# Moving the last attention layer's value copy from ScalarE to VectorE, splitting the third layer's norm into two stages, and reordering the stage schedule

A Trainium2 kernel in raw Bass, reviewed for correctness before it was run.

## The reference

~~~python
import numpy as np
import jax
import jax.numpy as jnp
def _softmax(x, axis=-1):
    return jax.nn.softmax(x, axis=axis)
def _gelu(x):
    return jax.nn.gelu(x, approximate=True)
def _silu(x):
    return jax.nn.silu(x)
def _sigmoid(x):
    return jax.nn.sigmoid(x)
def _layernorm(x, axis=-1, eps=1e-05):
    m = jnp.mean(x, axis=axis, keepdims=True)
    v = jnp.var(x, axis=axis, keepdims=True)
    return (x - m) / jnp.sqrt(v + eps)
def _scatter_add(tgt, idx, src, axis=0):
    return tgt.at[idx].add(src)
def _segment_sum(src, seg, n):
    return jax.ops.segment_sum(src, seg, n)
kernel_name = 'mk_adj_resnorm_d4_adj_r2_5505fa'
def setup_inputs(seed: int=0):
    np.random.seed(seed)
    _w = jnp.asarray
    def _rec_inputs():
        import jax
        import jax.numpy as jnp
        _gk = jax.random.key(seed)
        x = -0.0002928 + 1 * jax.random.normal(jax.random.fold_in(_gk, 1), (32, 256, 256), jnp.float32)
        _a = jax.random.bernoulli(jax.random.fold_in(_gk, 2), 0.0625, (32, 256, 256))
        _a = jnp.logical_or(_a, jnp.swapaxes(_a, -1, -2))
        _a = jnp.logical_or(_a, jnp.eye(256, dtype=bool))
        adj = _a
        return (x, adj)
    x, adj = _rec_inputs()
    def _L0_gnn_setup():
        import jax, jax.numpy as jnp
        import numpy as np
        QUERY_DIM = 256
        HEADS = 4
        DIM_HEAD = 64
        INNER = HEADS * DIM_HEAD
        B, N = (4, 1024)
        key = jax.random.key(seed)
        ks = jax.random.split(key, 6)
        s = 1.0 / np.sqrt(QUERY_DIM)
        x = jax.random.normal(ks[0], (B, N, QUERY_DIM), dtype=jnp.float32)
        adjacency_mask = jax.random.randint(ks[1], (B, N, N), 0, 2) > 0
        Wq = jax.random.normal(ks[2], (QUERY_DIM, INNER), dtype=jnp.float32) * s
        Wk = jax.random.normal(ks[3], (QUERY_DIM, INNER), dtype=jnp.float32) * s
        Wv = jax.random.normal(ks[4], (QUERY_DIM, INNER), dtype=jnp.float32) * s
        Wo = jax.random.normal(ks[5], (INNER, QUERY_DIM), dtype=jnp.float32) * (1.0 / np.sqrt(INNER))
        bo = jnp.zeros((QUERY_DIM,), dtype=jnp.float32)
        return {'x': x, 'adjacency_mask': adjacency_mask, 'Wq': Wq, 'Wk': Wk, 'Wv': Wv, 'Wo': Wo, 'bo': bo}
    _L0_gnn_all = _L0_gnn_setup()
    _L0_gnn_in = {k: v for k, v in _L0_gnn_all.items() if k in ('Wq', 'Wk', 'Wv', 'Wo', 'bo')}
    del _L0_gnn_all
    def _L1_gnn_setup():
        import jax, jax.numpy as jnp
        import numpy as np
        B, N, IN, OUT, H = (16, 512, 256, 256, 4)
        key = jax.random.key(seed)
        ks = jax.random.split(key, 10)
        s = 0.03
        return {'h': jax.random.normal(ks[0], (B, N, IN), jnp.float32), 'adj': jax.random.randint(ks[1], (B, N, N), 0, 2) > 0, 'W': jax.random.normal(ks[2], (H, OUT, IN), jnp.float32) * s, 'bW': jax.random.normal(ks[3], (H, OUT), jnp.float32) * s, 'attn': jax.random.normal(ks[4], (H, OUT, OUT), jnp.float32) * s, 'A_w': jax.random.normal(ks[5], (OUT, OUT * H), jnp.float32) * s, 'fc_w': jax.random.normal(ks[6], (OUT, IN), jnp.float32) * s, 'g1_w': jax.random.normal(ks[7], (OUT, OUT), jnp.float32) * s, 'g2_w': jax.random.normal(ks[8], (OUT, OUT), jnp.float32) * s, 'gbias': jax.random.normal(ks[9], (OUT,), jnp.float32) * s}
    _L1_gnn_all = _L1_gnn_setup()
    _L1_gnn_in = {k: v for k, v in _L1_gnn_all.items() if k in ('W', 'bW', 'attn', 'A_w', 'fc_w', 'g1_w', 'g2_w', 'gbias')}
    del _L1_gnn_all
    def _L2_gnn_setup():
        import jax, jax.numpy as jnp
        import numpy as np
        HEAD_NUM = 8
        THRESHOLD = 0.1
        NEG = -10000000000.0
        COS_EPS = 1e-08
        B, S, D = (8, 512, 256)
        D_OUT = 256
        key = jax.random.key(seed)
        ks = jax.random.split(key, 12)
        embs = jax.random.normal(ks[0], (B, S, D), dtype=jnp.float32)
        lengths = jax.random.randint(ks[1], (B,), S // 2, S + 1)
        pad = jnp.arange(S)[None, :] >= lengths[:, None]
        score_mask = pad[:, :, None] | pad[:, None, :]
        sc = 1.0 / np.sqrt(D)
        mk = lambda k, shp: jax.random.normal(k, shp, dtype=jnp.float32) * sc
        return {'embs': embs, 'score_mask': score_mask, 'map_w': mk(ks[2], (D, D)), 'map_b': jnp.zeros((D,), jnp.float32), 'q_w': mk(ks[3], (D, D)), 'q_b': jnp.zeros((D,), jnp.float32), 'k_w': mk(ks[4], (D, D)), 'k_b': jnp.zeros((D,), jnp.float32), 'gcn_map_w': mk(ks[5], (D_OUT, D)), 'gcn_map_b': jnp.zeros((D_OUT,), jnp.float32), 'gcn_W': jax.random.normal(ks[6], (D_OUT // HEAD_NUM, D_OUT // HEAD_NUM), dtype=jnp.float32) * (1.0 / np.sqrt(D_OUT // HEAD_NUM))}
    _L2_gnn_all = _L2_gnn_setup()
    _L2_gnn_in = {k: v for k, v in _L2_gnn_all.items() if k in ('map_w', 'map_b', 'q_w', 'q_b', 'k_w', 'k_b', 'gcn_map_w', 'gcn_map_b', 'gcn_W')}
    del _L2_gnn_all
    def _L3_gnn_setup():
        import jax, jax.numpy as jnp
        import numpy as np
        QUERY_DIM = 256
        HEADS = 4
        DIM_HEAD = 64
        INNER = HEADS * DIM_HEAD
        B, N = (4, 1024)
        key = jax.random.key(seed)
        ks = jax.random.split(key, 6)
        s = 1.0 / np.sqrt(QUERY_DIM)
        x = jax.random.normal(ks[0], (B, N, QUERY_DIM), dtype=jnp.float32)
        adjacency_mask = jax.random.randint(ks[1], (B, N, N), 0, 2) > 0
        Wq = jax.random.normal(ks[2], (QUERY_DIM, INNER), dtype=jnp.float32) * s
        Wk = jax.random.normal(ks[3], (QUERY_DIM, INNER), dtype=jnp.float32) * s
        Wv = jax.random.normal(ks[4], (QUERY_DIM, INNER), dtype=jnp.float32) * s
        Wo = jax.random.normal(ks[5], (INNER, QUERY_DIM), dtype=jnp.float32) * (1.0 / np.sqrt(INNER))
        bo = jnp.zeros((QUERY_DIM,), dtype=jnp.float32)
        return {'x': x, 'adjacency_mask': adjacency_mask, 'Wq': Wq, 'Wk': Wk, 'Wv': Wv, 'Wo': Wo, 'bo': bo}
    _L3_gnn_all = _L3_gnn_setup()
    _L3_gnn_in = {k: v for k, v in _L3_gnn_all.items() if k in ('Wq', 'Wk', 'Wv', 'Wo', 'bo')}
    del _L3_gnn_all
    return {'x': x, 'adj': adj, 'L0_gnn_Wq': _L0_gnn_in['Wq'], 'L0_gnn_Wk': _L0_gnn_in['Wk'], 'L0_gnn_Wv': _L0_gnn_in['Wv'], 'L0_gnn_Wo': _L0_gnn_in['Wo'], 'L0_gnn_bo': _L0_gnn_in['bo'], 'L1_gnn_W': _L1_gnn_in['W'], 'L1_gnn_bW': _L1_gnn_in['bW'], 'L1_gnn_attn': _L1_gnn_in['attn'], 'L1_gnn_A_w': _L1_gnn_in['A_w'], 'L1_gnn_fc_w': _L1_gnn_in['fc_w'], 'L1_gnn_g1_w': _L1_gnn_in['g1_w'], 'L1_gnn_g2_w': _L1_gnn_in['g2_w'], 'L1_gnn_gbias': _L1_gnn_in['gbias'], 'L2_gnn_map_w': _L2_gnn_in['map_w'], 'L2_gnn_map_b': _L2_gnn_in['map_b'], 'L2_gnn_q_w': _L2_gnn_in['q_w'], 'L2_gnn_q_b': _L2_gnn_in['q_b'], 'L2_gnn_k_w': _L2_gnn_in['k_w'], 'L2_gnn_k_b': _L2_gnn_in['k_b'], 'L2_gnn_gcn_map_w': _L2_gnn_in['gcn_map_w'], 'L2_gnn_gcn_map_b': _L2_gnn_in['gcn_map_b'], 'L2_gnn_gcn_W': _L2_gnn_in['gcn_W'], 'L3_gnn_Wq': _L3_gnn_in['Wq'], 'L3_gnn_Wk': _L3_gnn_in['Wk'], 'L3_gnn_Wv': _L3_gnn_in['Wv'], 'L3_gnn_Wo': _L3_gnn_in['Wo'], 'L3_gnn_bo': _L3_gnn_in['bo']}
def reference(x, adj, L0_gnn_Wq, L0_gnn_Wk, L0_gnn_Wv, L0_gnn_Wo, L0_gnn_bo, L1_gnn_W, L1_gnn_bW, L1_gnn_attn, L1_gnn_A_w, L1_gnn_fc_w, L1_gnn_g1_w, L1_gnn_g2_w, L1_gnn_gbias, L2_gnn_map_w, L2_gnn_map_b, L2_gnn_q_w, L2_gnn_q_b, L2_gnn_k_w, L2_gnn_k_b, L2_gnn_gcn_map_w, L2_gnn_gcn_map_b, L2_gnn_gcn_W, L3_gnn_Wq, L3_gnn_Wk, L3_gnn_Wv, L3_gnn_Wo, L3_gnn_bo):
    import jax
    import jax.numpy as jnp
    def _L0_gnn_ref(x, adjacency_mask, Wq, Wk, Wv, Wo, bo):
        import jax, jax.numpy as jnp
        import numpy as np
        QUERY_DIM = 256
        HEADS = 4
        DIM_HEAD = 64
        INNER = HEADS * DIM_HEAD
        B, N = (4, 1024)
        scale = DIM_HEAD ** (-0.5)
        def split_heads(t):
            b, n, _ = t.shape
            return t.reshape(b, n, HEADS, DIM_HEAD).transpose(0, 2, 1, 3)
        q = split_heads(x @ Wq)
        k = split_heads(x @ Wk)
        v = split_heads(x @ Wv)
        sim = jnp.einsum('bhid,bhjd->bhij', q, k) * scale
        neg = -jnp.finfo(sim.dtype).max
        sim = jnp.where(adjacency_mask[:, None, :, :], sim, neg)
        attn = jax.nn.softmax(sim, axis=-1)
        out = jnp.einsum('bhij,bhjd->bhid', attn, v)
        out = out.transpose(0, 2, 1, 3).reshape(x.shape[0], x.shape[1], INNER)
        return out @ Wo + bo
    def _L1_gnn_ref(h, adj, W, bW, attn, A_w, fc_w, g1_w, g2_w, gbias):
        import jax, jax.numpy as jnp
        import numpy as np
        B, N, IN, OUT, H = (16, 512, 256, 256, 4)
        Wh = jnp.einsum('bni,hoi->bhno', h, W) + bW[None, :, None, :]
        e = jnp.einsum('bhno,hop->bhnp', Wh, attn)
        scores = jnp.einsum('bhnp,bhmp->bhnm', e, Wh)
        A_mat = jnp.tanh(jnp.where(adj[:, None, :, :], scores, 0.0))
        hp = jax.nn.relu(jnp.einsum('bhnm,bhmo->bhno', A_mat, Wh))
        cat = jnp.transpose(hp, (0, 2, 1, 3)).reshape(hp.shape[0], hp.shape[2], -1)
        ha = cat @ A_w.T
        hf = h @ fc_w.T
        coeff = jax.nn.sigmoid(hf @ g1_w.T + ha @ g2_w.T + gbias)
        return hf * coeff + ha * (1.0 - coeff)
    def _L2_gnn_ref(embs, score_mask, map_w, map_b, q_w, q_b, k_w, k_b, gcn_map_w, gcn_map_b, gcn_W):
        import jax, jax.numpy as jnp
        import numpy as np
        HEAD_NUM = 8
        THRESHOLD = 0.1
        NEG = -10000000000.0
        COS_EPS = 1e-08
        B, S, D = (8, 512, 256)
        D_OUT = 256
        b, s, d = embs.shape
        h, dk = (HEAD_NUM, d // HEAD_NUM)
        sm = score_mask[:, None, :, :]
        keep = (~sm[..., 0:1]).astype(embs.dtype)
        m = embs @ map_w.T + map_b
        sem = m.reshape(b, s, h, dk).transpose(0, 2, 1, 3)
        norm = jnp.maximum(jnp.linalg.norm(sem, axis=-1, keepdims=True), COS_EPS)
        n = sem / norm
        cos = jnp.einsum('bhsd,bhtd->bhst', n, n)
        cos = cos * (~sm).astype(cos.dtype)
        cos_adj = (cos > THRESHOLD).astype(embs.dtype)
        q = (m @ q_w.T + q_b).reshape(b, s, h, dk).transpose(0, 2, 1, 3)
        k = (m @ k_w.T + k_b).reshape(b, s, h, dk).transpose(0, 2, 1, 3)
        scores = jnp.einsum('bhsd,bhtd->bhst', q, k) / jnp.sqrt(jnp.asarray(dk, embs.dtype))
        scores = jnp.where(sm, NEG, scores)
        p_attn = jax.nn.softmax(scores, axis=-1) * keep
        adj = cos_adj * p_attn
        hk = gcn_map_w.shape[0] // h
        sem_h = (embs @ gcn_map_w.T + gcn_map_b).reshape(b, s, h, hk).transpose(2, 0, 1, 3)
        adj_h = adj.transpose(1, 0, 2, 3)
        Ax = jnp.einsum('hbst,hbtd->hbsd', adj_h, sem_h)
        AxW = Ax @ gcn_W.T
        denom = adj_h.sum(-1, keepdims=True) + 1.0
        out = jax.nn.relu(AxW / denom)
        out = out.transpose(1, 2, 0, 3).reshape(b, s, h * hk)
        return out
    def _L3_gnn_ref(x, adjacency_mask, Wq, Wk, Wv, Wo, bo):
        import jax, jax.numpy as jnp
        import numpy as np
        QUERY_DIM = 256
        HEADS = 4
        DIM_HEAD = 64
        INNER = HEADS * DIM_HEAD
        B, N = (4, 1024)
        scale = DIM_HEAD ** (-0.5)
        def split_heads(t):
            b, n, _ = t.shape
            return t.reshape(b, n, HEADS, DIM_HEAD).transpose(0, 2, 1, 3)
        q = split_heads(x @ Wq)
        k = split_heads(x @ Wk)
        v = split_heads(x @ Wv)
        sim = jnp.einsum('bhid,bhjd->bhij', q, k) * scale
        neg = -jnp.finfo(sim.dtype).max
        sim = jnp.where(adjacency_mask[:, None, :, :], sim, neg)
        attn = jax.nn.softmax(sim, axis=-1)
        out = jnp.einsum('bhij,bhjd->bhid', attn, v)
        out = out.transpose(0, 2, 1, 3).reshape(x.shape[0], x.shape[1], INNER)
        return out @ Wo + bo
    x = _layernorm(x + _L0_gnn_ref(x, adj, L0_gnn_Wq, L0_gnn_Wk, L0_gnn_Wv, L0_gnn_Wo, L0_gnn_bo), axis=-1)
    x = _layernorm(x + _L1_gnn_ref(x, adj, L1_gnn_W, L1_gnn_bW, L1_gnn_attn, L1_gnn_A_w, L1_gnn_fc_w, L1_gnn_g1_w, L1_gnn_g2_w, L1_gnn_gbias), axis=-1)
    x = _layernorm(x + _L2_gnn_ref(x, adj, L2_gnn_map_w, L2_gnn_map_b, L2_gnn_q_w, L2_gnn_q_b, L2_gnn_k_w, L2_gnn_k_b, L2_gnn_gcn_map_w, L2_gnn_gcn_map_b, L2_gnn_gcn_W), axis=-1)
    x = _layernorm(x + _L3_gnn_ref(x, adj, L3_gnn_Wq, L3_gnn_Wk, L3_gnn_Wv, L3_gnn_Wo, L3_gnn_bo), axis=-1)
    return x
_drawn_inputs = setup_inputs
def setup_inputs(seed=0):
    import zlib
    import numpy as np
    out = dict(_drawn_inputs(seed))
    spreads = {'L0_gnn_bo': (0.0, 0.1),
     'L2_gnn_map_b': (0.0, 0.788),
     'L2_gnn_q_b': (0.0, 0.8),
     'L2_gnn_k_b': (0.0, 0.8),
     'L2_gnn_gcn_map_b': (0.0, 0.294),
     'L3_gnn_bo': (0.0, 0.1)}
    factors = {'L1_gnn_gbias': 5.95}
    for name, (base, spread) in spreads.items():
        noise = np.random.default_rng([zlib.crc32(name.encode()), seed]).standard_normal(out[name].shape)
        drawn = base * np.exp(spread * noise) if base else spread * noise
        out[name] = jnp.asarray(drawn.astype(out[name].dtype))
    for name, factor in factors.items():
        out[name] = (out[name] * factor).astype(out[name].dtype)
    return out
~~~

## The kernel before

This version passed the check below.

Parts that the change does not touch are left out, as marked.

~~~python
from contextlib import ExitStack
import numpy as np
import concourse.bass as bass
import concourse.mybir as mybir
from concourse.alu_op_type import AluOpType as ALU
ACT = mybir.ActivationFunctionType
AX_X = mybir.AxisListType.X
F32 = mybir.dt.float32
F32R = mybir.dt.float32r
BF16 = mybir.dt.bfloat16
U8 = mybir.dt.uint8
GRAPHS, NODES, DIM = 32, 256, 256
P = 128
T = NODES // P
HA, DHA = 4, 64
HG = 4
HS, DHS = 8, 32
COS_MIN = 0.1
COS_EPS = 1e-8
LN_EPS = 1e-5
MASKED = -3.3e38
MAX_FLOOR = -1e30
BANK = 512
SCHEDULE = [
    ("a_inputs", 0), ("a_x_t", 0), ("d_scores", 2), ("g_mix", 1), ("a_qkv", 0), ("g_norm_out", 1),
    ("d_norm", 2), ("a_scores", 0), ("d_probs_01", 2), ("d_probs_23", 2), ("a_exps", 0), ("a_norm", 0),
    ("d_values", 2), ("d_out", 2), ("b_x_t", 1), ("a_probs_01", 0), ("a_probs_23", 0),
    ("b_project", 1), ("a_values", 0), ("b_unit_t", 1), ("d_norm_out", 2),
    ("b_head_0", 1), ("b_scale_0", 1), ("a_out", 0),
    ("b_head_1", 1), ("b_scale_1", 1),
    ("b_head_2", 1), ("a_sum", 0), ("b_scale_2", 1),
    ("b_head_3", 1), ("a_norm_out", 0), ("b_scale_3", 1), ("g_x_t", 0),
    ("b_head_4", 1), ("b_scale_4", 1), ("g_0", 0),
    ("b_head_5", 1), ("b_scale_5", 1), ("g_1", 0),
    ("b_head_6", 1), ("g_p_0", 0), ("b_scale_6", 1), ("g_2", 0),
    ("b_head_7", 1), ("g_p_1", 0), ("b_scale_7", 1), ("g_3", 0),
    ("b_head_8", 1), ("g_p_2", 0), ("g_4", 0), ("b_head_9", 1), ("g_ha_0", 0), ("g_p_3", 0), ("b_out", 1),
    ("g_ha_1", 0), ("d_x_t", 1), ("g_ha_t", 0), ("d_qkv", 1), ("g_gate", 0),
]
LAG = 2
class Signal:
    def __init__(self, ctx, nc, name, per=1):
        self.sem = ctx.enter_context(nc.semaphore(name))
        self.per = per
    def at(self, g, k=1):
        return g * self.per + k
    def all(self, g):
        return g * self.per + self.per
def apart(eng):
    eng.nop(nofuse=True)
def later(g):
    return not isinstance(g, int) or g > 0
class Names:
    pass
def norm_signals(ctx, nc, name):
    N = Names()
    N.sum = Signal(ctx, nc, f"{name}_sum")
    N.stats = Signal(ctx, nc, f"{name}_stats")
    N.var = Signal(ctx, nc, f"{name}_var")
    N.eps = Signal(ctx, nc, f"{name}_eps")
    N.rstd = Signal(ctx, nc, f"{name}_rstd")
    N.out = Signal(ctx, nc, f"{name}_out")
    return N
def norm_buffers(ctx, nc, N, name, rows):
    N.r = rows
    N.st = ctx.enter_context(nc.sbuf_tensor(f"{name}_st", [P, T, 6], F32))
    N.mv = ctx.enter_context(nc.sbuf_tensor(f"{name}_mv", [P, T, 2], F32))
    N.ve = ctx.enter_context(nc.sbuf_tensor(f"{name}_ve", [P, T], F32))
    N.rs = ctx.enter_context(nc.sbuf_tensor(f"{name}_rs", [P, T], F32))
# ... lines 70 to 91 left out
def attention_layer(ctx, nc, name, banks, rows, split):
    L = Names()
    L.banks = banks
    L.split = split
    L.x_t_psum = Signal(ctx, nc, f"{name}_x_t_psum")
    L.x_t_hi = Signal(ctx, nc, f"{name}_x_t_hi")
# ... lines 98 to 109 left out
    L.p_t_dve = Signal(ctx, nc, f"{name}_p_t_dve", HA // 2)
    L.o_psum = Signal(ctx, nc, f"{name}_o_psum")
    L.o_hi = Signal(ctx, nc, f"{name}_o_hi")
    L.o_sb = Signal(ctx, nc, f"{name}_o_sb")
    L.y_psum = Signal(ctx, nc, f"{name}_y_psum")
    L.x_bias = Signal(ctx, nc, f"{name}_x_bias")
    L.mask = Signal(ctx, nc, f"{name}_mask")
    L.norm = norm_signals(ctx, nc, name)
    def sb(what, shape, dt=F32):
        return ctx.enter_context(nc.sbuf_tensor(f"{name}_{what}", shape, dt))
# ... lines 120 to 126 left out
    return L
def view(bank, inner=NODES):
    return bank[:, :].rearrange("p (a n) -> p a n", n=inner)
def pe_transpose_rows(pe, out_bank, rows, ident):
# ... lines 131 to 141 left out
def part(t, *at):
    return tuple(half[at] for half in t) if isinstance(t, tuple) else t[at]
def pe_feature_major(pe, out_bank, w, x_t):
    for jt in range(T):
# ... lines 146 to 157 left out
def pe_attention(pe, L, C, x):
    B = L.banks
# ... lines 160 to 187 left out
    def values(g):
        for pair in range(HA // 2):
            pe.wait_ge(L.p_t_act.sem, L.p_t_act.at(g, pair + 1))
            pe.wait_ge(L.p_t_dve.sem, L.p_t_dve.at(g, pair + 1))
            for jt in range(T):
                for half in range(2):
                    h = 2 * pair + half
                    last = pe.matmul(B[0][half * DHA:(half + 1) * DHA, pair * NODES:(pair + 1) * NODES],
                                     L.v[:, jt, h * DHA:(h + 1) * DHA], L.pt[:, h, jt, :],
                                     start=(jt == 0), stop=(jt == T - 1))
        last.then_inc(L.o_psum.sem, 1)
    def out(g):
        pe.wait_ge(L.o_sb.sem, L.o_sb.at(g))
        pe_node_major(pe, B[1], L.ot, L.wo).then_inc(L.y_psum.sem, 1)
    return x_t, qkv, scores, probs, values, out
def act_attention(act, L):
    B = L.banks
    def x_t(g):
        act.wait_ge(L.x_t_psum.sem, L.x_t_psum.at(g))
        if L.split:
            act.activation(L.xt[0], view(B[0]), ACT.Copy).then_inc(L.x_t_hi.sem, 1)
        else:
            act.activation(L.xt, view(B[0]), ACT.Copy).then_inc(L.x_t_sb.sem, 1)
    def qkv(g):
        for n, dst in enumerate((L.qt, L.kt)):
            act.wait_ge(L.qkv_psum.sem, L.qkv_psum.at(g, n + 1))
            act.activation(dst[:, :, :], view(B[1 + n]), ACT.Copy).then_inc(L.qk_sb.sem, 1)
    def scores(g):
        for h in range(HA):
            if later(g):
                act.wait_ge(L.p_t_psum.sem, L.p_t_psum.at(g - 1, h + 1))
            act.wait_ge(L.shift.sem, L.shift.at(g, h + 1))
            for it in range(T):
                last = act.activation(L.e[:, h, it, :], B[h][:, it * NODES:(it + 1) * NODES], ACT.Exp,
                                      bias=L.sh[:, h, it:it + 1], scale=DHA ** -0.5,
                                      accum_out=L.sums[:, h, it:it + 1])
            last.then_inc(L.exp.sem, 1)
    def probs(g, heads):
        for h in heads:
            if h % 2 == 0:
                if later(g):
                    act.wait_ge(L.o_psum.sem, L.o_psum.all(g - 1))
                act.wait_ge(L.p_t_psum.sem, L.p_t_psum.at(g, h + 1))
                act.activation(L.pt[:, h, :, :], view(B[h]), ACT.Copy).then_inc(L.p_t_act.sem, 1)
    def values(g):
        act.wait_ge(L.o_psum.sem, L.o_psum.at(g))
        if L.split:
            act.activation(L.ot[0], view(B[0]), ACT.Copy).then_inc(L.o_hi.sem, 1)
        else:
            act.activation(L.ot, view(B[0]), ACT.Copy).then_inc(L.o_sb.sem, 1)
    return x_t, qkv, scores, probs, values
def dve_lower(dve, bank, halves):
    return dve.tensor_tensor(halves[1], view(bank), halves[0].bitcast(F32), ALU.subtract)
def dve_attention(dve, L):
    B = L.banks
    def x_t(g):
        dve.wait_ge(L.x_t_hi.sem, L.x_t_hi.at(g))
        dve_lower(dve, B[0], L.xt).then_inc(L.x_t_sb.sem, 1)
    def values(g):
        dve.wait_ge(L.o_hi.sem, L.o_hi.at(g))
        dve_lower(dve, B[0], L.ot).then_inc(L.o_sb.sem, 1)
    def qkv(g):
        if later(g):
            dve.wait_ge(L.o_psum.sem, L.o_psum.all(g - 1))
        dve.wait_ge(L.qkv_psum.sem, L.qkv_psum.at(g, 3))
        dve.tensor_copy(L.v[:, :, :], view(B[3])).then_inc(L.v_sb.sem, 1)
    def scores(g):
        for h in range(HA):
            if later(g):
                dve.wait_ge(L.shift.sem, L.shift.at(g - 1, h + 1))
            dve.wait_ge(L.s_psum.sem, L.s_psum.at(g, h + 1))
            dve.reduce_max(L.mx[:, h, :], view(B[h]), AX_X).then_inc(L.max.sem, 1)
    def normalise(g):
        for h in range(HA):
            dve.wait_ge(L.exp.sem, L.exp.at(g, h + 1))
            dve.reciprocal(L.iv[:, h, :], L.sums[:, h, :]).then_inc(L.inv.sem, 1)
        for h in range(HA):
            dve.wait_ge(L.inv.sem, L.inv.at(g, h + 1))
            for it in range(T):
                last = dve.tensor_scalar(L.e[:, h, it, :], L.e[:, h, it, :], L.iv[:, h, it:it + 1],
                                         None, ALU.mult)
            last.then_inc(L.p.sem, 1)
    def probs(g, heads):
        for h in heads:
            if h % 2 == 1:
                if later(g):
                    dve.wait_ge(L.o_psum.sem, L.o_psum.all(g - 1))
                dve.wait_ge(L.p_t_psum.sem, L.p_t_psum.at(g, h + 1))
                dve.tensor_copy(L.pt[:, h, :, :], view(B[h])).then_inc(L.p_t_dve.sem, 1)
    def finish(g):
        dve.wait_ge(L.x_bias.sem, L.x_bias.at(g))
        dve.wait_ge(L.y_psum.sem, L.y_psum.at(g))
        dve.tensor_tensor(L.norm.r[:, :, :], view(B[1]), L.xb[:, :, :], ALU.add).then_inc(L.norm.sum.sem, 1)
        dve_norm_stats(dve, L.norm, g)
    return x_t, qkv, scores, normalise, probs, values, finish
# ... lines 283 to 304 left out
def build(nc, d, out_dram):
    with ExitStack() as ctx:
        def sb(name, shape, dt=F32):
            return ctx.enter_context(nc.sbuf_tensor(name, shape, dt))
        def signal(name, per=1):
            return Signal(ctx, nc, name, per)
        banks = [ctx.enter_context(nc.psum_tensor(f"bank{i}", [P, BANK], F32)) for i in range(8)]
        BA, BB = banks[:4], banks[4:]
        C = Names()
# ... lines 314 to 320 left out
        PLACE = T * NODES
        def places(name, count, dt):
# ... lines 323 to 328 left out
            return at
        def split(at, first):
            return at(first), at(first + 1)
        def split_sb(name, shape):
# ... lines 333 to 336 left out
        A = attention_layer(ctx, nc, "l0", BA, x1, split=True)
        D = attention_layer(ctx, nc, "l3", BB, x3, split=False)
        A.e, A.pt, A.qt, A.kt, A.v, A.xb = a32(0, 4), a32(4, 4), a32(4), a32(5), a32(8), x1
        A.xt, A.ot = split(a32r, 2), split(a32r, 4)
        D.e, D.pt, D.qt, D.kt, D.v, D.xb = b32(4, 4), b32(8, 4), b32(1), b32(2), b32(3), x3
        D.xt, D.ot = b32(0), b32(4)
        A.wq, A.wk, A.wv, A.wo = (split_sb(f"l0_w{n}", [P, T, DIM]) for n in "qkvo")
        D.wq, D.wk, D.wv, D.wo = (sb(f"l3_w{n}", [P, T, DIM])[:, :, :] for n in "qkvo")
        G = Names()
# ... lines 346 to 365 left out
        G.pr, G.df, G.x_ha, G.ha = a32(0), a32(1), a32(2), a32(3)
        G.xt = split(a32r, 0)
        G.wh = [split(a32r, 2), split(a32r, 4)]
        G.zt = [split(a32r, 6), split(a32r, 8)]
        G.am = [split(a32r, 10), split(a32r, 12)]
        G.hpt = [split(a32r, 14 + 2 * h) for h in range(HG)]
        G.hat = split(a32r, 6)
        G.w_t = [split_sb(f"g_w_t{h}", [P, T, DIM]) for h in range(HG)]
        G.w_z = [split_sb(f"g_w_z{h}", [P, T, DIM]) for h in range(HG)]
# ... lines 375 to 379 left out
        S = Names()
# ... lines 381 to 406 left out
        W = Names()
# ... lines 408 to 415 left out
        w_loaded = ctx.enter_context(nc.semaphore("w_loaded"))
        gcn_zero = ctx.enter_context(nc.semaphore("gcn_zero"))
        const_ready = ctx.enter_context(nc.semaphore("const_ready"))
        w_psum = ctx.enter_context(nc.semaphore("w_psum"))
        w_sb = ctx.enter_context(nc.semaphore("w_sb"))
        w_hi = ctx.enter_context(nc.semaphore("w_hi"))
# ... lines 422 to 562 left out
        SETUP_COPIES = 4 * HG + 6 + 3 + 3 + 2 + 2 + 3 + 4
# ... lines 564 to 618 left out
        def _(pe):
# ... lines 620 to 665 left out
            def g_ha(g, nt, heads):
# ... lines 667 to 672 left out
                return last
            def g_ha_t(g):
                pe.wait_ge(G.ha_sb.sem, G.ha_sb.at(g))
                pe_transpose_rows(pe, BA[3], G.ha, C.ident).then_inc(G.ha_t_psum.sem, 1)
            def g_gate(g):
                pe.wait_ge(G.ha_t_sb.sem, G.ha_t_sb.at(g))
                for nt in range(T):
# ... lines 680 to 685 left out
            def slot_a(stage, g):
# ... lines 687 to 727 left out
                elif stage == "g_4":
                    g_s(g, 3)
                    pe_node_major(pe, BA[0], G.xt, G.w_f).then_inc(G.hf_psum.sem, 1)
                elif stage == "g_ha_0":
                    pe.wait_ge(G.hp.sem, G.hp.at(g, HG - 1))
                    pe.wait_ge(G.wh_f.sem, G.wh_f.at(g, HG))
                    g_ha(g, 0, range(HG - 1))
                elif stage == "g_ha_1":
                    pe.wait_ge(G.tanh.sem, G.tanh.at(g, HG))
                    g_ha(g, 1, range(HG - 1))
                    pe.wait_ge(G.hp.sem, G.hp.at(g, HG))
                    g_ha(g, 0, (HG - 1,))
                    g_ha(g, 1, (HG - 1,)).then_inc(G.ha_psum.sem, 1)
                elif stage == "g_ha_t":
                    g_ha_t(g)
                elif stage == "g_gate":
                    g_gate(g)
            def b_x_t(g):
                pe.wait_ge(G.norm.out.sem, G.norm.out.at(g))
                pe_transpose_rows(pe, BB[0], x2, C.ident).then_inc(S.x_t_psum.sem, 1)
# ... lines 748 to 758 left out
            def b_scores(g, h):
# ... lines 760 to 763 left out
                elif h == 1:
                    pe.wait_ge(S.unit_sb.sem, S.unit_sb.at(g))
                else:
                    pe.wait_ge(S.exp.sem, S.exp.at(g, h - 1))
                rows = slice(DHS * (h % 4), DHS * (h % 4) + DHS)
# ... lines 769 to 774 left out
            def b_cos(g, h):
                if h == 0:
                    pe.wait_ge(S.unit_sb.sem, S.unit_sb.at(g))
                    pe.wait_ge(S.qk_sb.sem, S.qk_sb.at(g, 2))
                else:
                    pe.wait_ge(S.cut.sem, S.cut.at(g, h))
                rows = slice(DHS * (h % 4), DHS * (h % 4) + DHS)
# ... lines 782 to 785 left out
            def b_transpose(g, h):
                pe.wait_ge(S.a.sem, S.a.at(g, h + 1))
                if h == 4:
                    pe.wait_ge(S.o_sb.sem, S.o_sb.at(g, 1))
                elif h % 2:
                    pe.wait_ge(S.a_t_act.sem, S.a_t_act.at(g, (h + 1) // 2))
# ... lines 792 to 798 left out
            def b_values(g, half):
                pe.wait_ge(S.a_t_act.sem, S.a_t_act.at(g, 2 * half + 2))
                pe.wait_ge(S.a_t_dve.sem, S.a_t_dve.at(g, 2 * half + 2))
                for jt in range(T):
                    for n in range(4):
                        h = 4 * half + n
                        last = pe.matmul(BB[3][n * DHS:(n + 1) * DHS, 0:NODES], S.sem[:, jt, h * DHS:(h + 1) * DHS],
                                         S.at[:, n, jt, :], start=(jt == 0), stop=(jt == T - 1))
                last.then_inc(S.o_psum.sem, 1)
            def b_out(g):
                pe.wait_ge(S.o_sb.sem, S.o_sb.at(g, 2))
                pe_transpose_rows(pe, BB[0], S.ot, C.ident).then_inc(S.y_psum.sem, 1)
            def b_head(g, n):
                if n == 0:
                    b_scores(g, 0)
                    b_scores(g, 1)
                    b_cos(g, 0)
                else:
                    if n in (5, 9):
                        b_values(g, n // 8)
# ... lines 819 to 824 left out
            def slot_b(stage, g):
                if stage == "b_x_t":
                    b_x_t(g)
                elif stage == "b_project":
                    b_project(g)
                elif stage == "b_unit_t":
                    b_unit_t(g)
                elif stage.startswith("b_head"):
                    b_head(g, int(stage[7:]))
                elif stage == "b_out":
                    b_out(g)
                elif stage == "d_x_t":
                    pe.wait_ge(S.norm.out.sem, S.norm.out.at(g))
                    d_x_t(g)
                elif stage == "d_qkv":
                    d_qkv(g)
                elif stage == "d_scores":
                    d_scores(g)
                elif stage == "d_probs_01":
                    d_probs(g, (0, 1))
                elif stage == "d_probs_23":
                    d_probs(g, (2, 3))
                elif stage == "d_values":
                    d_values(g)
                elif stage == "d_out":
                    d_out(g)
            loop(pe, slot_a, slot_b)
        @block.scalar
        def _(act):
            act.wait_ge(w_sb, SETUP_COPIES)
            a_x_t, a_qkv, a_scores, a_probs, a_values = act_attention(act, A)
            d_x_t, d_qkv, d_scores, d_probs, d_values = act_attention(act, D)
            def g_z(g, h):
                act.wait_ge(G.z_psum.sem, G.z_psum.at(g, h + 1))
                for dt in range(T):
                    last = act.activation(G.zt[h % 2][0][:, dt, :], BA[0][:, dt * NODES:(dt + 1) * NODES], ACT.Identity,
                                          bias=G.b_z[:, dt, h:h + 1])
                last.then_inc(G.z_hi.sem, 1)
            def g_s(g, h):
                act.wait_ge(G.s_psum.sem, G.s_psum.at(g, h + 1))
                if h == 0:
                    act.wait_ge(G.c_sb.sem, G.c_sb.at(g))
                if h >= 2:
                    act.wait_ge(G.a.sem, G.a.at(g, h - 1))
                elif later(g):
                    act.wait_ge(G.a.sem, G.a.all(g - 1))
                for mt in range(T):
                    last = act.activation(G.th[:, h % 2, mt, :], BA[2][:, mt * NODES:(mt + 1) * NODES], ACT.Tanh,
                                          bias=G.c[:, mt, h:h + 1])
                last.then_inc(G.tanh.sem, 1)
            def g_a(g, h):
                act.wait_ge(G.a_f.sem, G.a_f.at(g, h + 1))
                act.activation(G.am[h % 2][0], G.th[:, h % 2, :, :], ACT.Copy).then_inc(G.a_hi.sem, 1)
            def g_wh(g, h):
                act.wait_ge(G.wh_f.sem, G.wh_f.at(g, h + 1))
                act.activation(G.wh[h % 2][0], G.whf[:, h % 2, :, :], ACT.Copy).then_inc(G.wh_hi.sem, 1)
            def g_hp(g, h):
                act.wait_ge(G.p_psum.sem, G.p_psum.at(g, h + 1))
                act.activation(G.hpt[h][0], view(BA[3]), ACT.Relu).then_inc(G.hp_hi.sem, 1)
            def slot_a(stage, g):
                if stage == "a_x_t":
                    a_x_t(g)
                elif stage == "a_qkv":
                    a_qkv(g)
                elif stage == "a_exps":
                    a_scores(g)
                elif stage == "a_probs_01":
                    a_probs(g, (0, 1))
                elif stage == "a_probs_23":
                    a_probs(g, (2, 3))
                elif stage == "a_values":
                    a_values(g)
                elif stage == "g_x_t":
                    act.wait_ge(G.x_t_psum.sem, G.x_t_psum.at(g))
                    act.activation(G.xt[0], view(BA[0]), ACT.Copy).then_inc(G.x_t_hi.sem, 1)
                elif stage == "g_0":
                    g_wh(g, 0)
# ... lines 902 to 914 left out
                elif stage == "g_3":
# ... lines 916 to 918 left out
                    g_z(g, 3)
                elif stage == "g_4":
                    g_s(g, 3)
                    g_a(g, 3)
                elif stage == "g_ha_1":
                    act.wait_ge(G.ha_psum.sem, G.ha_psum.at(g))
                    if later(g):
# ... lines 926 to 928 left out
                    for nt in range(T):
                        last = act.activation(G.ha[:, nt, :], BA[1 + nt][:, 0:DIM], ACT.Copy)
                    last.then_inc(G.ha_sb.sem, 1)
                elif stage == "g_ha_t":
                    act.wait_ge(G.ha_t_psum.sem, G.ha_t_psum.at(g))
                    act.activation(G.hat[0], view(BA[3]), ACT.Copy).then_inc(G.ha_t_hi.sem, 1)
                elif stage == "g_gate":
                    act.wait_ge(G.pre.sem, G.pre.at(g))
                    act.activation(G.pr, G.pr, ACT.Tanh, scale=0.5).then_inc(G.gate.sem, 1)
            def exps(g, h):
                act.wait_ge(S.shift.sem, S.shift.at(g, h + 1))
                if h >= 2:
                    act.wait_ge(S.cut.sem, S.cut.at(g, h - 1))
                else:
                    if later(g):
                        act.wait_ge(S.cut.sem, S.cut.all(g - 1))
# ... lines 945 to 948 left out
            def copy_t(g, h):
                if h % 2 == 0:
                    act.wait_ge(S.a_t_psum.sem, S.a_t_psum.at(g, h + 1))
                    act.activation(S.at[:, h % 4, :, :], view(BB[3]), ACT.Copy).then_inc(S.a_t_act.sem, 1)
            def relu(g, half):
                act.wait_ge(S.o_psum.sem, S.o_psum.at(g, half + 1))
                act.activation(S.ot[:, half, :], BB[3][:, 0:NODES], ACT.Relu).then_inc(S.o_sb.sem, 1)
            def slot_b(stage, g):
                if stage == "b_x_t":
                    act.wait_ge(S.x_t_psum.sem, S.x_t_psum.at(g))
                    act.activation(S.xt, view(BB[0]), ACT.Copy).then_inc(S.x_t_sb.sem, 1)
                elif stage == "b_project":
                    for n, (dst, bias) in enumerate(((S.qt, S.b_q), (S.kt, S.b_k))):
                        act.wait_ge(S.qk_psum.sem, S.qk_psum.at(g, n + 1))
                        for jt in range(T):
                            last = act.activation(dst[:, jt, :], BB[2 + n][:, jt * NODES:(jt + 1) * NODES], ACT.Identity,
                                                  bias=bias[:, jt:jt + 1])
                        last.then_inc(S.qk_sb.sem, 1)
                elif stage == "b_unit_t":
                    act.wait_ge(S.unit_psum.sem, S.unit_psum.at(g))
                    act.activation(S.ut[:, :, :], view(BB[1]), ACT.Copy).then_inc(S.unit_sb.sem, 1)
                elif stage.startswith("b_head"):
                    n = int(stage[7:])
                    if n in (5, 9):
                        relu(g, n // 8)
                    if n == 0:
                        exps(g, 0)
                    if n + 1 < HS:
                        exps(g, n + 1)
                    if 1 <= n <= HS:
                        copy_t(g, n - 1)
                elif stage == "d_x_t":
                    d_x_t(g)
                elif stage == "d_qkv":
                    d_qkv(g)
                elif stage == "d_scores":
                    d_scores(g)
                elif stage == "d_probs_01":
                    d_probs(g, (0, 1))
                elif stage == "d_probs_23":
                    d_probs(g, (2, 3))
                elif stage == "d_values":
                    d_values(g)
            loop(act, slot_a, slot_b)
        @block.vector
        def _(dve):
            dve.wait_ge(const_ready, 5)
            copies = dve_setup(dve)
            assert copies == SETUP_COPIES, copies
            dve.wait_ge(w_sb, SETUP_COPIES)
            a_x_t, a_qkv, a_scores, a_normalise, a_probs, a_values, a_finish = dve_attention(dve, A)
            _, d_qkv, d_scores, d_normalise, d_probs, _, d_finish = dve_attention(dve, D)
            def g_wh(g, h):
                dve.wait_ge(G.wh_psum.sem, G.wh_psum.at(g, h + 1))
                if h >= 2:
                    dve.wait_ge(G.wh_sb.sem, G.wh_sb.at(g, h - 1))
                for it in range(T):
                    last = dve.tensor_tensor(G.whf[:, h % 2, it, :], BA[1][:, it * DIM:(it + 1) * DIM],
                                             G.b_wh[:, h * DIM:(h + 1) * DIM], ALU.add)
                last.then_inc(G.wh_f.sem, 1)
            def g_z(g, h):
                dve.wait_ge(G.z_hi.sem, G.z_hi.at(g, h + 1))
                for dt in range(T):
                    last = dve.scalar_tensor_tensor(G.zt[h % 2][1][:, dt, :], BA[0][:, dt * NODES:(dt + 1) * NODES],
                                                    G.b_z[:, dt, h:h + 1], G.zt[h % 2][0][:, dt, :].bitcast(F32),
                                                    ALU.add, ALU.subtract)
                last.then_inc(G.z_sb.sem, 1)
            def g_a(g, h):
                dve.wait_ge(G.tanh.sem, G.tanh.at(g, h + 1))
                if h == 0:
                    dve.wait_ge(G.adj_sb.sem, G.adj_sb.at(g))
                dve.tensor_tensor(G.th[:, h % 2, :, :], G.th[:, h % 2, :, :], G.adj_t[:, :, :], ALU.mult)\
                    .then_inc(G.a_f.sem, 1)
            def g_hp(g, h):
                dve.wait_ge(G.hp_hi.sem, G.hp_hi.at(g, h + 1))
                dve.scalar_tensor_tensor(G.hpt[h][1], view(BA[3]), 0.0, G.hpt[h][0].bitcast(F32),
                                         ALU.max, ALU.subtract).then_inc(G.hp.sem, 1)
            def slot_a(stage, g):
                if stage == "a_x_t":
# ... lines 1028 to 1030 left out
                elif stage == "a_values":
                    a_values(g)
                elif stage == "a_scores":
                    a_scores(g)
                elif stage == "a_norm":
                    a_normalise(g)
                elif stage == "a_probs_01":
                    a_probs(g, (0, 1))
                elif stage == "a_probs_23":
                    a_probs(g, (2, 3))
                elif stage == "a_sum":
# ... lines 1042 to 1044 left out
                elif stage == "g_x_t":
# ... lines 1046 to 1048 left out
                    dve.wait_ge(G.x_t_hi.sem, G.x_t_hi.at(g))
                    dve_lower(dve, BA[0], G.xt).then_inc(G.x_t_sb.sem, 1)
                elif stage == "g_0":
                    g_wh(g, 0)
# ... lines 1053 to 1069 left out
                elif stage == "g_3":
                    g_a(g, 2)
                    g_wh(g, 3)
                    g_z(g, 3)
                elif stage == "g_4":
                    g_a(g, 3)
                elif stage == "g_ha_t":
                    dve.wait_ge(G.ha_sb.sem, G.ha_sb.at(g))
                    dve.wait_ge(G.hf_psum.sem, G.hf_psum.at(g))
                    dve.tensor_tensor(G.df, view(BA[0]), G.ha, ALU.subtract).then_inc(G.diff.sem, 1)
                    dve.wait_ge(G.ha_t_hi.sem, G.ha_t_hi.at(g))
                    dve_lower(dve, BA[3], G.hat).then_inc(G.ha_t_sb.sem, 1)
                elif stage == "g_gate":
                    dve.wait_ge(G.gate_psum.sem, G.gate_psum.at(g))
                    for nt in range(T):
# ... lines 1085 to 1100 left out
            def cut(g, h):
                dve.wait_ge(S.cos_psum.sem, S.cos_psum.at(g, h + 1))
                dve.wait_ge(S.exp.sem, S.exp.at(g, h + 1))
                if h >= 2:
                    dve.wait_ge(S.a_t_psum.sem, S.a_t_psum.at(g, h - 1))
                else:
                    if later(g):
                        dve.wait_ge(S.a_t_psum.sem, S.a_t_psum.all(g - 1))
# ... lines 1109 to 1120 left out
            def maxima(g, h):
                dve.wait_ge(S.s_psum.sem, S.s_psum.at(g, h + 1))
                if h == 0:
                    if later(g):
                        dve.wait_ge(S.shift.sem, S.shift.all(g - 1))
                dve.reduce_max(S.mx[:, h, :], view(BB[h % 2]), AX_X).then_inc(S.max.sem, 1)
            def copy_t(g, h):
                if h % 2 == 1:
                    dve.wait_ge(S.a_t_psum.sem, S.a_t_psum.at(g, h + 1))
                    dve.tensor_copy(S.at[:, h % 4, :, :], view(BB[3])).then_inc(S.a_t_dve.sem, 1)
            def slot_b(stage, g):
                if stage == "b_project":
# ... lines 1133 to 1144 left out
                                      S.inv[:, :].rearrange("p (h a) -> p h a", a=1).broadcast_to([P, T * HS, DHS]),
                                      ALU.mult).then_inc(S.unit.sem, 1)
                    dve.wait_ge(S.sem_psum.sem, S.sem_psum.at(g))
                    for it in range(T):
                        last = dve.tensor_tensor(S.sem[:, it, :], BB[0][:, it * DIM:(it + 1) * DIM], S.b_s[:, :], ALU.add)
                    last.then_inc(S.sem_sb.sem, 1)
                elif stage.startswith("b_head"):
                    n = int(stage[7:])
                    if n == 0:
                        maxima(g, 0)
                        maxima(g, 1)
                        cut(g, 0)
                    else:
                        if n + 1 < HS:
                            maxima(g, n + 1)
                        if n < HS:
                            cut(g, n)
                        if n - 1 < HS:
                            copy_t(g, n - 1)
                elif stage.startswith("b_scale"):
                    scale(g, int(stage[8:]))
                elif stage == "b_out":
                    dve.wait_ge(S.y_psum.sem, S.y_psum.at(g))
                    if later(g):
                        dve.wait_ge(stored.sem, stored.all(g - 1))
                    dve.tensor_tensor(S.norm.r[:, :, :], view(BB[0]), x2[:, :, :], ALU.add).then_inc(S.norm.sum.sem, 1)
                    dve_norm_stats(dve, S.norm, g)
                    dve_norm_out(dve, S.norm, g)
                elif stage == "d_qkv":
                    d_qkv(g)
                elif stage == "d_scores":
                    d_scores(g)
                elif stage == "d_norm":
                    d_normalise(g)
                elif stage == "d_probs_01":
                    d_probs(g, (0, 1))
                elif stage == "d_probs_23":
                    d_probs(g, (2, 3))
                elif stage == "d_out":
                    d_finish(g)
                elif stage == "d_norm_out":
                    dve_norm_out(dve, D.norm, g)
            loop(dve, slot_a, slot_b)
        @block.gpsimd
        def _(pool):
            pool.memset(W.gcn, 0.0).then_inc(gcn_zero, 1)
            pool.memset(C.ident[:, :], 0.0).then_inc(const_ready, 1)
            pool.memset(C.minus_one[:, :], -1.0)
            pool.memset(C.minus_half[:, :], -0.5).then_inc(const_ready, 1)
            pool.memset(C.ones[:, :], 1.0).then_inc(const_ready, 1)
            pool.wait_ge(const_ready, 3)
            pool.affine_select(out=C.ident[:, :], in_=C.ident[:, :], compare_op=ALU.not_equal, fill=1.0, base=0,
                               pattern=[[-1, P]], channel_multiplier=1).then_inc(const_ready, 1)
            pool.wait_ge(const_ready, 4)
            pool.tensor_copy(C.ident_bf[:, :], C.ident[:, :]).then_inc(const_ready, 1)
            pool.wait_ge(w_loaded, 16 * n_loads)
            pool.wait_ge(w_sb, SETUP_COPIES)
            a_scores, a_finish = pool_attention(pool, A, C)
            d_scores, d_finish = pool_attention(pool, D, C)
            def g_wh(g, h):
                pool.wait_ge(G.wh_hi.sem, G.wh_hi.at(g, h + 1))
                pool.tensor_tensor(G.wh[h % 2][1], G.whf[:, h % 2, :, :], G.wh[h % 2][0].bitcast(F32),
                                   ALU.subtract).then_inc(G.wh_sb.sem, 1)
            def g_a(g, h):
                pool.wait_ge(G.a_hi.sem, G.a_hi.at(g, h + 1))
                pool.tensor_tensor(G.am[h % 2][1], G.th[:, h % 2, :, :], G.am[h % 2][0].bitcast(F32),
                                   ALU.subtract).then_inc(G.a.sem, 1)
            def slot_a(stage, g):
                if stage == "a_inputs":
# ... lines 1214 to 1223 left out
                    pool.tensor_copy(G.adj_bf[:, :, :], adj_a[:, :, :]).then_inc(G.adj_bf_ready.sem, 1)
                elif stage == "a_scores":
                    a_scores(g)
                elif stage == "a_sum":
                    a_finish(g)
                elif stage == "g_0":
                    g_wh(g, 0)
                elif stage in ("g_1", "g_2", "g_3"):
                    g_a(g, int(stage[2:]) - 1)
                    g_wh(g, int(stage[2:]))
                elif stage == "g_4":
                    g_a(g, 3)
                elif stage == "g_ha_1":
                    pool.wait_ge(G.ha_sb.sem, G.ha_sb.at(g))
                    pool.wait_ge(A.norm.out.sem, A.norm.out.at(g))
# ... lines 1239 to 1262 left out
            def slot_b(stage, g):
                if stage == "b_x_t":
                    pool.wait_ge(adj_b_loaded.sem, adj_b_loaded.at(g, 16))
                    if later(g):
# ... lines 1267 to 1282 left out
                elif stage.startswith("b_head"):
# ... lines 1284 to 1290 left out
                    elif n < HS:
# ... lines 1292 to 1294 left out
                        if n + 1 < HS:
                            sum_drop(g, n + 1)
                elif stage == "b_out":
                    pool_norm(pool, S.norm, C, g)
                elif stage == "d_x_t":
                    pool_attention_mask(pool, D, g, adj_b)
                    pool.wait_ge(S.norm.out.sem, S.norm.out.at(g))
                    pool.wait_ge(D.x_t_psum.sem, D.x_t_psum.at(g))
                    pool_bias(pool, D, x3)
                elif stage == "d_scores":
                    d_scores(g)
                elif stage == "d_out":
                    d_finish(g)
            loop(pool, slot_a, slot_b)
INPUTS = ["x", "adj", "L0_gnn_Wq", "L0_gnn_Wk", "L0_gnn_Wv", "L0_gnn_Wo", "L0_gnn_bo", "L1_gnn_W", "L1_gnn_bW", "L1_gnn_attn",
# ... lines 1310 to 1312 left out
def kernel(**inputs):
# ... lines 1314 to 1317 left out
    for name in INPUTS:
        a = np.ascontiguousarray(inputs[name])
        arrays[f"in_{name}"] = a
        dram[name] = nc.dram_tensor(f"in_{name}", a.shape, mybir.dt.from_np(a.dtype), kind="ExternalInput").ap()
    out = nc.dram_tensor("out", (GRAPHS, NODES, DIM), F32, kind="ExternalOutput").ap()
# ... lines 1323 to 1326 left out
~~~

## The change

The change takes load off ScalarE: in the fourth layer (`D`), VectorE now copies the attention output from PSUM into `L.ot`. `d_values` moves ahead of `a_norm` in the schedule, so that copy does not queue behind the first layer's normalisation. The third layer's final norm is split into `b_out` (sum and statistics) and `b_norm_out` (the scaled write). The last relu part of layer two (`g_p_3`) sits between them, so VectorE has work while GpSimd computes the reciprocal standard deviation.

~~~diff
--- before.py
+++ after.py
@@ -22,10 +22,10 @@
 MAX_FLOOR = -1e30
 BANK = 512
 SCHEDULE = [
     ("a_inputs", 0), ("a_x_t", 0), ("d_scores", 2), ("g_mix", 1), ("a_qkv", 0), ("g_norm_out", 1),
-    ("d_norm", 2), ("a_scores", 0), ("d_probs_01", 2), ("d_probs_23", 2), ("a_exps", 0), ("a_norm", 0),
-    ("d_values", 2), ("d_out", 2), ("b_x_t", 1), ("a_probs_01", 0), ("a_probs_23", 0),
+    ("d_norm", 2), ("a_scores", 0), ("d_probs_01", 2), ("d_probs_23", 2), ("a_exps", 0),
+    ("d_values", 2), ("a_norm", 0), ("d_out", 2), ("b_x_t", 1), ("a_probs_01", 0), ("a_probs_23", 0),
     ("b_project", 1), ("a_values", 0), ("b_unit_t", 1), ("d_norm_out", 2),
     ("b_head_0", 1), ("b_scale_0", 1), ("a_out", 0),
     ("b_head_1", 1), ("b_scale_1", 1),
     ("b_head_2", 1), ("a_sum", 0), ("b_scale_2", 1),
@@ -33,10 +33,10 @@
     ("b_head_4", 1), ("b_scale_4", 1), ("g_0", 0),
     ("b_head_5", 1), ("b_scale_5", 1), ("g_1", 0),
     ("b_head_6", 1), ("g_p_0", 0), ("b_scale_6", 1), ("g_2", 0),
     ("b_head_7", 1), ("g_p_1", 0), ("b_scale_7", 1), ("g_3", 0),
-    ("b_head_8", 1), ("g_p_2", 0), ("g_4", 0), ("b_head_9", 1), ("g_ha_0", 0), ("g_p_3", 0), ("b_out", 1),
-    ("g_ha_1", 0), ("d_x_t", 1), ("g_ha_t", 0), ("d_qkv", 1), ("g_gate", 0),
+    ("b_head_8", 1), ("g_p_2", 0), ("g_4", 0), ("b_head_9", 1), ("g_ha_0", 0), ("b_out", 1), ("g_p_3", 0),
+    ("b_norm_out", 1), ("g_ha_1", 0), ("d_x_t", 1), ("g_ha_t", 0), ("d_qkv", 1), ("g_gate", 0),
 ]
 LAG = 2
 class Signal:
     def __init__(self, ctx, nc, name, per=1):
@@ -229,13 +229,11 @@
                     act.wait_ge(L.o_psum.sem, L.o_psum.all(g - 1))
                 act.wait_ge(L.p_t_psum.sem, L.p_t_psum.at(g, h + 1))
                 act.activation(L.pt[:, h, :, :], view(B[h]), ACT.Copy).then_inc(L.p_t_act.sem, 1)
     def values(g):
-        act.wait_ge(L.o_psum.sem, L.o_psum.at(g))
         if L.split:
+            act.wait_ge(L.o_psum.sem, L.o_psum.at(g))
             act.activation(L.ot[0], view(B[0]), ACT.Copy).then_inc(L.o_hi.sem, 1)
-        else:
-            act.activation(L.ot, view(B[0]), ACT.Copy).then_inc(L.o_sb.sem, 1)
     return x_t, qkv, scores, probs, values
 def dve_lower(dve, bank, halves):
     return dve.tensor_tensor(halves[1], view(bank), halves[0].bitcast(F32), ALU.subtract)
 def dve_attention(dve, L):
@@ -243,10 +241,14 @@
     def x_t(g):
         dve.wait_ge(L.x_t_hi.sem, L.x_t_hi.at(g))
         dve_lower(dve, B[0], L.xt).then_inc(L.x_t_sb.sem, 1)
     def values(g):
-        dve.wait_ge(L.o_hi.sem, L.o_hi.at(g))
-        dve_lower(dve, B[0], L.ot).then_inc(L.o_sb.sem, 1)
+        if L.split:
+            dve.wait_ge(L.o_hi.sem, L.o_hi.at(g))
+            dve_lower(dve, B[0], L.ot).then_inc(L.o_sb.sem, 1)
+        else:
+            dve.wait_ge(L.o_psum.sem, L.o_psum.at(g))
+            dve.tensor_copy(L.ot, view(B[0])).then_inc(L.o_sb.sem, 1)
     def qkv(g):
         if later(g):
             dve.wait_ge(L.o_psum.sem, L.o_psum.all(g - 1))
         dve.wait_ge(L.qkv_psum.sem, L.qkv_psum.at(g, 3))
@@ -852,9 +854,9 @@
         @block.scalar
         def _(act):
             act.wait_ge(w_sb, SETUP_COPIES)
             a_x_t, a_qkv, a_scores, a_probs, a_values = act_attention(act, A)
-            d_x_t, d_qkv, d_scores, d_probs, d_values = act_attention(act, D)
+            d_x_t, d_qkv, d_scores, d_probs, _ = act_attention(act, D)
             def g_z(g, h):
                 act.wait_ge(G.z_psum.sem, G.z_psum.at(g, h + 1))
                 for dt in range(T):
                     last = act.activation(G.zt[h % 2][0][:, dt, :], BA[0][:, dt * NODES:(dt + 1) * NODES], ACT.Identity,
@@ -986,19 +988,17 @@
                 elif stage == "d_probs_01":
                     d_probs(g, (0, 1))
                 elif stage == "d_probs_23":
                     d_probs(g, (2, 3))
-                elif stage == "d_values":
-                    d_values(g)
             loop(act, slot_a, slot_b)
         @block.vector
         def _(dve):
             dve.wait_ge(const_ready, 5)
             copies = dve_setup(dve)
             assert copies == SETUP_COPIES, copies
             dve.wait_ge(w_sb, SETUP_COPIES)
             a_x_t, a_qkv, a_scores, a_normalise, a_probs, a_values, a_finish = dve_attention(dve, A)
-            _, d_qkv, d_scores, d_normalise, d_probs, _, d_finish = dve_attention(dve, D)
+            _, d_qkv, d_scores, d_normalise, d_probs, d_values, d_finish = dve_attention(dve, D)
             def g_wh(g, h):
                 dve.wait_ge(G.wh_psum.sem, G.wh_psum.at(g, h + 1))
                 if h >= 2:
                     dve.wait_ge(G.wh_sb.sem, G.wh_sb.at(g, h - 1))
@@ -1168,8 +1168,9 @@
                     if later(g):
                         dve.wait_ge(stored.sem, stored.all(g - 1))
                     dve.tensor_tensor(S.norm.r[:, :, :], view(BB[0]), x2[:, :, :], ALU.add).then_inc(S.norm.sum.sem, 1)
                     dve_norm_stats(dve, S.norm, g)
+                elif stage == "b_norm_out":
                     dve_norm_out(dve, S.norm, g)
                 elif stage == "d_qkv":
                     d_qkv(g)
                 elif stage == "d_scores":
@@ -1179,8 +1180,10 @@
                 elif stage == "d_probs_01":
                     d_probs(g, (0, 1))
                 elif stage == "d_probs_23":
                     d_probs(g, (2, 3))
+                elif stage == "d_values":
+                    d_values(g)
                 elif stage == "d_out":
                     d_finish(g)
                 elif stage == "d_norm_out":
                     dve_norm_out(dve, D.norm, g)
~~~

## The check

The check is the build for the chip, then a run in the instruction-level simulator with its race detector on. The run must end, and the outputs must be finite and agree with the reference within bounds. The ways it can end:

A. it passes
B. a data race: two accesses to the same memory (SBUF, PSUM or DRAM) that nothing orders, a PSUM bank conflict among them
C. a semaphore race: a wait that different increments can meet, or an increment or clear that is not ordered with a wait and can change what the wait sees
D. deadlock or hang: instructions wait on each other for ever, whether the build finds the cycle, the simulator stops, or the run times out
E. NaN or inf turns up in an output or on the way
F. wrong values: finite, but they differ from the reference by more than the check allows
G. a read of memory that was never written or still holds another tile's data, or an access out of bounds
H. the build refuses the kernel: no space, an operand or instruction that the hardware rules do not allow, or a check of the builder such as low-precision accumulation
I. the chip stops the program with an error

## The review, before the run

**`D.ot` has a new writer.** `D.ot` is `b32(4)`, the first place of `D.e = b32(4, 4)`.
- Before the copy, head 0 of `D.e` is written by ScalarE (exp), scaled in place by VectorE and read by TensorE's transposes. The copy waits `L.o_psum.at(g)`, which TensorE raises after the value matmuls. Those wait on `p_t_act` and `p_t_dve`, which follow the transposes, so every earlier access is finished.
- After the copy, TensorE's `out` waits `L.o_sb.at(g)` and reads `L.ot`. The next exp into that place waits `shift`, reached through `s_psum`, `max` and `shift`. TensorE raises `s_psum` after its read of `L.ot`.
- A layer-three tensor sharing the place must already be ordered after TensorE's read. That read follows `o_sb`, so the change of writer does not weaken the ordering.

**PSUM bank `BB[0]`.** VectorE reads it after `o_psum`. TensorE's next instructions are `d_out`, which waits `o_sb`, and then `b_x_t`, which rewrites `BB[0]`. ScalarE touches the bank again only after `S.x_t_psum`. No two engines meet in it.

**Ordering ScalarE used to supply.**
- ScalarE's old wait on `o_psum` could have protected later writes. Its next layer-three step waits `S.x_t_psum`, a later TensorE event. Its rewrite of `L.pt` has its own wait, `L.o_psum.all(g - 1)`.
- Towards TensorE, the old `o_sb` carried the fact that ScalarE's exps and copies were done. TensorE still learns this from `L.p` (through `L.exp`) and `p_t_act`.

**Counts.** `o_sb` for `D` still gets one increment per graph from one engine. The ScalarE branch and its dispatch are both gone, and VectorE's `d_values` is bound and dispatched. Layer `A` keeps `o_hi` then `o_sb`.

**Deadlock at `d_values`.** VectorE now waits for `o_psum` before `a_norm`. TensorE needs `p_t_dve` (VectorE's `d_probs` stages, earlier), `p_t_act` (ScalarE's `d_probs`, before `a_exps`) and `a_scores` inputs (earlier). None needs `a_norm`, so there is no cycle.

**The `b_out` move.**
- TensorE's `b_out` waits `S.o_sb.at(g, 2)`, raised by ScalarE in `b_head_9`, which still precedes it.
- `BB[0]` last held head 6 scores. ScalarE's exp of that head precedes the relu that raises `o_sb`, and VectorE's maximum precedes that exp through `shift`. The bank's protection therefore did not come from `g_p_3`.
- `g_p_3` writes `BA[3]`, a different bank.

**The norm split.** The sum and statistics stay in `b_out`, GpSimd runs `pool_norm` in its `b_out`, and VectorE finishes in `b_norm_out`. GpSimd needs nothing that follows VectorE's `b_out`. `g_hp(g, 3)` needs TensorE and ScalarE, and it uses no norm buffer. `S.norm.out` is awaited in the `d_x_t` stages of TensorE and GpSimd, both after `b_norm_out`. Layers `A` and `D` already separate these two halves.

**Dispatch.** `b_norm_out` matches neither `b_head` nor `b_scale`, so the other engines' visible branches ignore it. `g_mix` with lag 1 belongs to `slot_a`, so dispatch is not by lag. The `b_` prefix is the natural key.

**Operands and numerics.** The Trainium skill's PSUM page lets VectorE read PSUM. Source and destination have the shapes the ScalarE copy used, in fp32, so the copy keeps the values. `D.v` is already filled by the same kind of `tensor_copy`.

**Least trusted place.** VectorE's wait on `stored.all(g - 1)` now comes before `g_hp(g, 3)`. The code that issues the store is not shown. It would hang only if that store waited on head 3 of layer two in the same trip. The store's data comes from `d_norm_out`, far earlier, so this is unlikely.

Chances: A 93%, B 2.5%, C 0.5%, D 2%, E 0.3%, F 0.7%, G 0.4%, H 0.5%, I 0.1%.

Forecast: A

## The result

The version passed the check.

## Which parts matter

Each of these was run through the same check:

- the change without its part at lines 26 to 27 (from `("d_norm", 2), ("a_scores", 0), ("d_probs_01", 2), ("d_probs_23", 2), `) of the kernel before: passed the check
- the change without its part at lines 37 to 237 (from `("b_head_8", 1), ("g_p_2", 0), ("g_4", 0), ("b_head_9", 1), ("g_ha_0",`) of the kernel before: deadlocked ("DeadlockException: Deadlock detected! / simulate(): machine quiescent with 62 timeline(s) still parked — deadlock: /   core 0 I-125: parked on SemWait { wait: SyncWait { sync_type: semaphore, id: 157, ant_name: Some("l3_out"), wait_mode: sem_ge_reg, wait_value: None, wait_reg: Some("SP_tmp_122") }, receive_overhead_ns: 0 }")
- the change without its part at lines 247 to 248 (from `dve.wait_ge(L.o_hi.sem, L.o_hi.at(g))`) of the kernel before: was refused by the build ("AssertionError: tensor_tensor partition size mismatch: AP[0] has 2 partitions, AP[1] has 128 partitions /   line 568, in body: (slot_a if stage[0] in "ag" else slot_b)(stage, g) /   line 1181, in slot_b: d_values(g)")

## Why

The version passed. Two of the three parts removed broke the kernel, and each failure has a visible cause.

**The split norm.** Before the change, VectorE's `b_out` ended with `dve_norm_out(dve, S.norm, g)`. That call now sits under `elif stage == "b_norm_out":` and runs only if `SCHEDULE` contains that stage.

The run that undid lines 37 to 237 restored a schedule without `("b_norm_out", 1)` and deadlocked. In code order, VectorE's `b_out` comes first and leaves only the sum and statistics. TensorE's `d_x_t` comes later and runs `pe.wait_ge(S.norm.out.sem, S.norm.out.at(g))`, as does GpSimd's `d_x_t`. With the stage missing, nothing visible ever raises `S.norm.out`, so the fourth layer never starts.

The printed waiter is on `l3_out`, which `norm_signals` names for `D.norm.out`. Its register `SP_tmp_122` points to SyncE. That waiter is at the far end of the chain, not at its cause. The same run also restored ScalarE's `else` branch, but no ScalarE stage dispatches it for `D` any more, so it cannot be the cause.

**Where the new stage stands.** `b_norm_out` comes after `g_p_3` and before `g_ha_1`, `d_x_t` and `g_ha_t`. Placing it after `g_ha_t` would close a cycle:
- VectorE's `g_ha_t` waits `G.ha_t_hi`.
- ScalarE raises that signal only after `G.ha_t_psum`.
- TensorE raises `G.ha_t_psum` in its own `g_ha_t`, after its `d_x_t` has waited for `S.norm.out`.

This variant was not run.

**Dispatch of the new name.** The traceback prints `(slot_a if stage[0] in "ag" else slot_b)(stage, g)`. So `b_norm_out` reaches `slot_b`, where VectorE handles it.

**The copy's new engine.** VectorE now runs `dve.wait_ge(L.o_psum.sem, L.o_psum.at(g))` before `dve.tensor_copy(L.ot, view(B[0]))`. The matmuls behind `o_psum` waited on `p_t_act` and `p_t_dve`, so earlier accesses to head 0 of `D.e`, which shares `b32(4)`, are finished. TensorE's `out` waits `o_sb` before reading.

`o_sb` still gets one increment per graph for `D`. Had ScalarE kept its copy and its dispatch as well, there would have been two increments and two writers (not run).

**The branch on `L.split`.** For `D`, `L.ot` is a single array, not a pair. The run without the new `if` was refused: `AP[0] has 2 partitions, AP[1] has 128 partitions`. `halves[1]` indexed the array's first dimension and left its `T = 2` dimension in front. Had the build let it through, VectorE would have waited on `o_hi`, which ScalarE raises only when `L.split` is set (not run).

**`d_values` before `a_norm`.** The version with the old order also passed, so this move is not needed for correctness. The visible waits agree: `o_psum` for `D` does not depend on `a_norm`, and `a_norm` waits `L.exp` of layer `A`.

**What is not settled.** No run isolates the swap of `b_out` and `g_p_3`, or the ScalarE dispatch removal. Which third-layer tensors share `b32(4)` is in lines left out. The pass covers those orders, but the line that guards each cannot all be named. No timing is shown, so any gain is open.

## On a chip

The pass does not show that the chip runs faster or that VectorE's read of bank `BB[0]` never meets another engine there under real timing. The Trainium skill's PSUM page says that two engines in one bank and quadrant at the same time raise an error, that colliding reads mostly return wrong data, and that an increment attached to the producing instruction fires at its completion. The code attaches `o_psum` to a matmul and `o_sb` to the copy, but no chip run is shown.

## The review in hindsight

The review was right. The deciding steps were the count, "`o_sb` for `D` still gets one increment per graph from one engine", and the placement of the split norm, "`S.norm.out` is awaited in the `d_x_t` stages of TensorE and GpSimd, both after `b_norm_out`". The deadlocked run fits the second step: without the stage in the schedule, that wait has no producer.

On dispatch it argued from `g_mix` that the name's prefix, not the lag, chooses the slot. The traceback line `stage[0] in "ag"` confirms this.

It said that `o_psum` for `D` does not need `a_norm`. The run with the old order shows that the opposite order passes the check too.

Its least trusted place, the wait on `stored.all(g - 1)` now ahead of `g_hp(g, 3)`, held.

It left one thing open. It checked that `b_norm_out` comes before its consumers but did not work out how far it could move. The path from VectorE's `g_ha_t` back to TensorE's `d_x_t` is visible and gives that limit.

## What to carry to other kernels

When a stage is split in two, check that the schedule names the new half, that the dispatch reaches it, and that on its own engine it comes before every wait that depends on its signal, directly or through other engines. In the run without the schedule entry, the printed deadlock named a semaphore a whole layer downstream, so trace back to the first signal without a producer. When one builder serves two layers, check each operand's form in both: a pair indexed as `halves[1]` became a wrong slice of a single array, and the build refused it.
